# A change to a kernel

A Trainium2 kernel in raw Bass. Each change is traced through the code before it is run; then its result is given, and at the end why.

## The inputs

The reference program's inputs, by name, type and shape:

~~~text
r_dense_output: float32 [512, 128]
ids: int32 [512, 26]
tbl_0: float32 [1000, 128]
tbl_1: float32 [1250, 128]
tbl_2: float32 [1250, 128]
tbl_3: float32 [125000, 128]
tbl_4: float32 [1250, 128]
tbl_5: float32 [12500, 128]
tbl_6: float32 [1250, 128]
tbl_7: float32 [12500, 128]
tbl_8: float32 [12500, 128]
tbl_9: float32 [12500, 128]
tbl_10: float32 [12500, 128]
tbl_11: float32 [1250, 128]
tbl_12: float32 [1000, 128]
tbl_13: float32 [12500, 128]
tbl_14: float32 [12500, 128]
tbl_15: float32 [1250, 128]
tbl_16: float32 [1250, 128]
tbl_17: float32 [1000, 128]
tbl_18: float32 [12500, 128]
tbl_19: float32 [1000, 128]
tbl_20: float32 [1250, 128]
tbl_21: float32 [1250, 128]
tbl_22: float32 [1000, 128]
tbl_23: float32 [1000, 128]
tbl_24: float32 [1250, 128]
tbl_25: float32 [1000, 128]
W_top1: float32 [607, 512]
b_top1: float32 [512]
W_top2: float32 [512, 256]
b_top2: float32 [256]
W_top3: float32 [256, 1]
~~~

## The kernel

This version passes the check below.

~~~python
import concourse.bass as bass
from concourse import mybir
from contextlib import ExitStack
BATCH, DIM, TABLES = 512, 128, 26
FIELDS = TABLES + 1
PAIRS = FIELDS * (FIELDS - 1) // 2
HID1, HID2 = 512, 256
P = 128
TILES = BATCH // P
PAD = 32
QUADS = P // PAD
SLOTS = FIELDS - 1
KZ = -(-SLOTS // QUADS)
M1, M2 = HID1 // P, HID2 // P
GROUPS = [[26, 25, 24, 23], [22, 21, 20, 19], [18, 17, 16, 15], [14, 13, 12, 11],
          [10, 9, 8, 7], [6, 5, 4], [3, 2, 1]]
NG = len(GROUPS)
DVE_GROUPS = (NG + 1) // 2
ACT_GROUPS = NG // 2
SETS = 4
PER_SET = P // QUADS // SETS
SET_SAMPLES = P // SETS
def dlrm_tower(nc, dense, ids, tables, w1, b1, w2, b2, w3, out):
    fp32, i32 = mybir.dt.float32, mybir.dt.int32
    ALU, ACT = mybir.AluOpType, mybir.ActivationFunctionType
    ctx = ExitStack()
    with ctx:
        def sb(name, shape, dt=fp32):
            return ctx.enter_context(nc.sbuf_tensor(name, shape, dt))
        def ps(name, shape):
            return ctx.enter_context(nc.psum_tensor(name, shape, fp32))
        def sem(name):
            return ctx.enter_context(nc.semaphore(name))
        ids_sb = sb("ids_sb", [P, TILES, TABLES], i32)
        dense_sb = sb("dense_sb", [P, TILES, DIM])
        rows = sb("rows", [P, FIELDS, DIM])
        rows_last = sb("rows_last", [P, FIELDS, DIM])
        ident = sb("ident", [P, P])
        xT = sb("xT", [DIM, BATCH])
        CT = sb("CT", [DIM, P, PAD])
        Z = sb("Z", [P, KZ, P])
        w1z = sb("w1z", [P, KZ, HID1])
        w1x = sb("w1x", [P, 2, HID1])
        w1s = sb("w1s", [P, HID1])
        w2_sb = sb("w2_sb", [P, M1, HID2])
        w3_sb = sb("w3_sb", [P, M2])
        b1_sb = sb("b1_sb", [P, M1])
        b2_sb = sb("b2_sb", [P, M2])
        h1 = sb("h1", [P, M1, P])
        h2 = sb("h2", [P, M2, P])
        y = sb("y", [1, BATCH])
        pT = [ps(f"pT{i}", [P, 4, P]) for i in range(2)]
        pG = [ps(f"pG{i}", [P, PER_SET, P]) for i in range(2)]
        pH = [ps(f"pH{i}", [P, 4, P]) for i in range(2)]
        pY = pH[0][0:1, 3, :]
        ids_in = sem("ids_in")
        dense_in = sem("dense_in")
        wz_in = sem("wz_in")
        wx_in = sem("wx_in")
        w2_in = sem("w2_in")
        small_in = sem("small_in")
        gathered = [sem(f"gathered{i}") for i in range(NG)]
        gathered_last = [sem(f"gathered_last{i}") for i in range(NG)]
        w1z_zero = sem("w1z_zero")
        ct_zero = sem("ct_zero")
        ident_zero = sem("ident_zero")
        ident_ready = sem("ident_ready")
        w1s_ready = sem("w1s_ready")
        xT_ps = sem("xT_ps")
        xT_ready = sem("xT_ready")
        transposed = sem("transposed")
        ct_x = sem("ct_x")
        ct_dve = sem("ct_dve")
        ct_act = sem("ct_act")
        gram = sem("gram")
        z_dve = sem("z_dve")
        z_act = sem("z_act")
        h1_ps = sem("h1_ps")
        h1_dve = sem("h1_dve")
        h1_act = sem("h1_act")
        h2_ps = sem("h2_ps")
        h2_dve = sem("h2_dve")
        h2_act = sem("h2_act")
        y_ps = sem("y_ps")
        y_ready = sem("y_ready")
        out_done = sem("out_done")
        SMALL = 3
        block = ctx.enter_context(nc.Block())
        @block.sync
        def _(sp):
            sp.dma_start(ids_sb[:, :, :], ids.rearrange("(t p) f -> p t f", p=P)).then_inc(ids_in, 16)
            sp.dma_start(dense_sb[:, :, :], dense.rearrange("(t p) d -> p t d", p=P)).then_inc(dense_in, 16)
            sp.dma_start(w1x[:, 0, :], w1[0:DIM, :]).then_inc(wx_in, 16)
            sp.dma_start(w1x[:, 1, :], w1[DIM + PAIRS:2 * DIM + PAIRS, :]).then_inc(wx_in, 16)
            sp.wait_ge(w1z_zero, 1)
            row = DIM
            for f in range(SLOTS):
                n = SLOTS - f
                p0 = PAD * (f % QUADS) + f + 1
                sp.dma_start(w1z[p0:p0 + n, f // QUADS, :], w1[row:row + n, :]).then_inc(wz_in, 16)
                row += n
            sp.dma_start(w2_sb[:, :, :], w2.rearrange("(m p) n -> p m n", p=P)).then_inc(w2_in, 16)
            with nc.allow_non_contiguous_dma(reason="a few hundred bias and weight words"):
                sp.dma_start(b1_sb[:, :], b1.rearrange("(m p) -> p m", p=P)).then_inc(small_in, 16)
                sp.dma_start(b2_sb[:, :], b2.rearrange("(m p) -> p m", p=P)).then_inc(small_in, 16)
                sp.dma_start(w3_sb[:, :], w3.rearrange("(m p) o -> p (m o)", p=P)).then_inc(small_in, 16)
            sp.wait_ge(y_ready, TILES)
            sp.dma_start(out.rearrange("b o -> o b"), y[:, :]).then_inc(out_done, 16)
            sp.wait_ge(out_done, 16)
        @block.gpsimd
        def _(pool):
            def gather(buf, landed, t, i):
                for f in GROUPS[i]:
                    pool.indirect_dma_start(
                        out=buf[:, f, :], out_offset=None, in_=tables[f - 1][:, :],
                        in_offset=bass.IndirectOffsetOnAxis(ap=ids_sb[:, t, f - 1:f], axis=0)
                    ).then_inc(landed[i], 16)
            pool.memset(ident[:, :], 0.0).then_inc(ident_zero, 1)
            pool.wait_ge(ident_zero, 1)
            pool.affine_select(out=ident[:, :], in_=ident[:, :], compare_op=ALU.not_equal, fill=1.0,
                               base=0, pattern=[[-1, P]], channel_multiplier=1).then_inc(ident_ready, 1)
            pool.wait_ge(ids_in, 16)
            for t in range(TILES - 1):
                for i in range(NG):
                    if t >= 1:
                        pool.wait_ge(transposed, NG * (t - 1) + i + 1)
                    gather(rows, gathered, t, i)
            for i in range(NG):
                gather(rows_last, gathered_last, TILES - 1, i)
        def class_slots(j, slots):
            of_class = [i for i, f in enumerate(slots) if f % QUADS == j]
            return of_class[0], len(of_class)
        def move_blocks(copy, samples, source, slots, q0, products, done):
            width = len(slots)
            for s in samples:
                for j in range(QUADS):
                    first, n = class_slots(j, slots)
                    k0 = slots[first] // QUADS
                    src = source[PAD * s:PAD * (s + 1), 0:products,
                                 s * width + first:s * width + first + QUADS * (n - 1) + 1:QUADS]
                    dst = Z[PAD * j:PAD * (j + 1), k0:k0 + n, q0 * QUADS + s:(q0 + products - 1) * QUADS + s + 1:QUADS]
                    last = copy(dst.rearrange("p k q -> p q k"), src)
            last.then_inc(done, 1)
        def evacuate_group(copy, i, done):
            fields = GROUPS[i]
            n, lo = len(fields), fields[-1]
            copy(CT[:, :, lo:lo + n].rearrange("p b f -> p f b"), pT[i % 2][:, 0:n, :]).then_inc(done, 1)
        PART1 = list(range(QUADS, SLOTS))
        PART2 = list(range(0, QUADS))
        ALL = list(range(SLOTS))
        pG_small = pG[0][:, 0:QUADS, :].rearrange("p q c -> p (q c)").rearrange(
            "p (q c) -> p q c", c=QUADS * QUADS)
        @block.tensor
        def _(pe):
            def transposes(buf, t, i):
                if i == 2:
                    pe.wait_ge(ct_dve, DVE_GROUPS * t + 1)
                elif i >= 2:
                    pe.wait_ge(ct_act if i % 2 else ct_dve,
                               (ACT_GROUPS if i % 2 else DVE_GROUPS) * t + i // 2)
                for n, f in enumerate(sorted(GROUPS[i])):
                    last = nc.tensor.transpose(pT[i % 2][:, n, :], buf[:, f, :], ident[:, :])
                last.then_inc(transposed, 1)
            def products(target, q, slots):
                nc_slots = CT[:, QUADS * q:QUADS * (q + 1), slots[0]:slots[-1] + 1]
                return nc.tensor.matmul(target, CT[:, QUADS * q:QUADS * (q + 1), :].rearrange("p s f -> p (s f)"),
                                        nc_slots, start=True, stop=True)
            def product_sets(t, slots):
                for r in range(SETS):
                    if r >= 2:
                        pe.wait_ge(z_dve, SETS * t + r - 1)
                        pe.wait_ge(z_act, SETS * t + r - 1)
                    for q in range(PER_SET):
                        target = pG[r % 2][:, q, 0:QUADS * len(slots)].rearrange("p (s f) -> p s f", s=QUADS)
                        last = products(target, r * PER_SET + q, slots)
                    last.then_inc(gram, 1)
            def upper_layers(t):
                pe.wait_ge(h1_dve, t + 1)
                pe.wait_ge(h1_act, t + 1)
                for m in range(M2):
                    for k in range(M1):
                        last = nc.tensor.matmul(pH[m][:, 2, :], w2_sb[:, k, m * P:(m + 1) * P], h1[:, k, :],
                                                start=(k == 0), stop=(k == M1 - 1))
                    last.then_inc(h2_ps, 1)
                pe.wait_ge(h2_dve, t + 1)
                pe.wait_ge(h2_act, t + 1)
                for k in range(M2):
                    last = nc.tensor.matmul(pY, w3_sb[:, k:k + 1], h2[:, k, :],
                                            start=(k == 0), stop=(k == M2 - 1))
                last.then_inc(y_ps, 1)
            def layer1_pairs(m, k, start, stop, **kw):
                rows_k = PAD * (min(SLOTS - QUADS * k, QUADS))
                return nc.tensor.matmul(pH[m // 2][:, m % 2, :], w1z[0:rows_k, k, m * P:(m + 1) * P], Z[0:rows_k, k, :],
                                        start=start, stop=stop, **kw)
            pe.wait_ge(ident_ready, 1)
            pe.wait_ge(dense_in, 16)
            for t in range(TILES):
                last = nc.tensor.transpose(pT[1][:, t, :], dense_sb[:, t, :], ident[:, :])
            last.then_inc(xT_ps, 1)
            pe.wait_ge(xT_ready, 1)
            with pe.Fori(0, TILES - 1) as t:
                for i in range(NG):
                    pe.wait_ge(gathered[i], 16 * len(GROUPS[i]) * (t + 1))
                    transposes(rows, t, i)
                pe.wait_ge(ct_x, t + 1)
                pe.wait_ge(ct_dve, DVE_GROUPS * (t + 1))
                pe.wait_ge(ct_act, ACT_GROUPS * (t + 1))
                product_sets(t, ALL)
                pe.wait_ge(wz_in, 16 * SLOTS)
                pe.wait_ge(w1s_ready, 1)
                pe.wait_ge(z_dve, SETS * (t + 1))
                pe.wait_ge(z_act, SETS * (t + 1))
                pe.wait_ge(y_ready, t)
                for m in range(M1):
                    for k in range(KZ):
                        layer1_pairs(m, k, k == 0, False)
                    last = nc.tensor.matmul(pH[m // 2][:, m % 2, :], w1s[:, m * P:(m + 1) * P],
                                            xT[:, bass.ds(t * P, P)], start=False, stop=True)
                    if m % 2:
                        last.then_inc(h1_ps, 1)
                pe.wait_ge(w2_in, 16)
                pe.wait_ge(small_in, 16 * SMALL)
                upper_layers(t)
            t = TILES - 1
            for i in range(NG - 1):
                pe.wait_ge(gathered_last[i], 16 * len(GROUPS[i]))
                transposes(rows_last, t, i)
            pe.wait_ge(ct_x, t + 1)
            pe.wait_ge(ct_dve, DVE_GROUPS * t + DVE_GROUPS - 1)
            pe.wait_ge(ct_act, ACT_GROUPS * t + ACT_GROUPS)
            product_sets(t, PART1)
            pe.wait_ge(y_ready, t)
            for m in range(M1):
                nc.tensor.matmul(pH[m // 2][:, m % 2, :], w1s[:, m * P:(m + 1) * P], xT[:, t * P:(t + 1) * P],
                                 start=(m % 2 == 0), stop=False, skip_group_check=True)
            pe.wait_ge(gathered_last[NG - 1], 16 * len(GROUPS[NG - 1]))
            transposes(rows_last, t, NG - 1)
            pe.wait_ge(ct_dve, DVE_GROUPS * (t + 1))
            pe.wait_ge(z_dve, SETS * t + 3)
            pe.wait_ge(z_act, SETS * t + 3)
            for q in range(P // QUADS):
                target = pG_small[:, q, :].rearrange("p (s f) -> p s f", s=QUADS)
                last = products(target, q, PART2)
            last.then_inc(gram, 1)
            pe.wait_ge(z_dve, SETS * (t + 1))
            pe.wait_ge(z_act, SETS * (t + 1))
            for m in range(M1):
                for k in range(1, KZ):
                    layer1_pairs(m, k, False, False, skip_group_check=True)
            pe.wait_ge(z_dve, SETS * (t + 1) + 1)
            pe.wait_ge(z_act, SETS * (t + 1) + 1)
            for m in range(M1):
                last = layer1_pairs(m, 0, False, True, skip_group_check=True)
                if m % 2:
                    last.then_inc(h1_ps, 1)
            upper_layers(t)
        @block.scalar
        def _(act):
            def copy(dst, src):
                return nc.scalar.copy(dst, src)
            def hidden(t):
                act.wait_ge(h1_ps, 2 * (t + 1))
                for m in (2, 3):
                    last = nc.scalar.activation(h1[:, m, :], pH[1][:, m % 2, :], ACT.Relu, bias=b1_sb[:, m:m + 1])
                last.then_inc(h1_act, 1)
                act.wait_ge(h2_ps, M2 * (t + 1))
                nc.scalar.activation(h2[:, 1, :], pH[1][:, 2, :], ACT.Relu, bias=b2_sb[:, 1:2]).then_inc(h2_act, 1)
            def fields(t):
                for i in range(1, NG, 2):
                    act.wait_ge(transposed, NG * t + i + 1)
                    evacuate_group(copy, i, ct_act)
            def blocks(t, slots):
                for r in range(SETS):
                    act.wait_ge(gram, SETS * t + r + 1)
                    move_blocks(copy, (2, 3), pG[r % 2], slots, r * PER_SET, PER_SET, z_act)
            act.wait_ge(ct_zero, 1)
            act.wait_ge(small_in, 16 * SMALL)
            with act.Fori(0, TILES - 1) as t:
                fields(t)
                blocks(t, ALL)
                hidden(t)
            t = TILES - 1
            fields(t)
            blocks(t, PART1)
            act.wait_ge(gram, SETS * TILES + 1)
            move_blocks(copy, (2, 3), pG_small, PART2, 0, P // QUADS, z_act)
            hidden(t)
        @block.vector
        def _(dve):
            def copy(dst, src):
                return nc.vector.tensor_copy(dst, src)
            def hidden(t, y_dst):
                dve.wait_ge(h1_ps, 2 * t + 1)
                for m in (0, 1):
                    last = nc.vector.tensor_scalar(h1[:, m, :], pH[0][:, m, :], b1_sb[:, m:m + 1], 0.0,
                                                   ALU.add, ALU.max)
                last.then_inc(h1_dve, 1)
                dve.wait_ge(h2_ps, M2 * t + 1)
                nc.vector.tensor_scalar(h2[:, 0, :], pH[0][:, 2, :], b2_sb[:, 0:1], 0.0,
                                        ALU.add, ALU.max).then_inc(h2_dve, 1)
                dve.wait_ge(y_ps, t + 1)
                nc.vector.tensor_copy(y_dst, pY).then_inc(y_ready, 1)
            def group(t, i):
                dve.wait_ge(transposed, NG * t + i + 1)
                evacuate_group(copy, i, ct_dve)
            def blocks(t, slots):
                for r in range(SETS):
                    dve.wait_ge(gram, SETS * t + r + 1)
                    move_blocks(copy, (0, 1), pG[r % 2], slots, r * PER_SET, PER_SET, z_dve)
            nc.vector.memset(CT[:, :, FIELDS:PAD], 0.0).then_inc(ct_zero, 1)
            nc.vector.memset(w1z[:, :, :], 0.0).then_inc(w1z_zero, 1)
            dve.wait_ge(xT_ps, 1)
            copy(xT[:, :], pT[1][:, :, :].rearrange("p t b -> p (t b)")).then_inc(xT_ready, 1)
            dve.wait_ge(wx_in, 32)
            nc.vector.tensor_tensor(w1s[:, :], w1x[:, 0, :], w1x[:, 1, :], ALU.add).then_inc(w1s_ready, 1)
            dve.wait_ge(xT_ready, 1)
            dve.wait_ge(small_in, 16 * SMALL)
            with dve.Fori(0, TILES - 1) as t:
                copy(CT[:, :, 0:1].rearrange("p b f -> p (b f)"), xT[:, bass.ds(t * P, P)]).then_inc(ct_x, 1)
                for i in range(0, NG, 2):
                    group(t, i)
                blocks(t, ALL)
                hidden(t, y[:, bass.ds(t * P, P)])
            t = TILES - 1
            copy(CT[:, :, 0:1].rearrange("p b f -> p (b f)"), xT[:, t * P:(t + 1) * P]).then_inc(ct_x, 1)
            for i in range(0, NG - 1, 2):
                group(t, i)
            blocks(t, PART1)
            group(t, NG - 1)
            dve.wait_ge(gram, SETS * TILES + 1)
            move_blocks(copy, (0, 1), pG_small, PART2, 0, P // QUADS, z_dve)
            hidden(t, y[:, t * P:(t + 1) * P])
_INS = (["r_dense_output", "ids"] + [f"tbl_{i}" for i in range(TABLES)]
        + ["W_top1", "b_top1", "W_top2", "b_top2", "W_top3"])
def kernel(**inputs):
    import numpy as _np
    import concourse.bacc as _bacc
    from concourse import mybir as _mybir
    from concourse.bass_utils import run_bass_kernel_spmd as _run
    nc = _bacc.Bacc("TRN2", target_bir_lowering=False, num_devices=1)
    arrays, args = {}, []
    for name in _INS:
        a = _np.ascontiguousarray(inputs[name])
        arrays[f"in_{name}_dram"] = a
        args.append(nc.dram_tensor(f"in_{name}_dram", a.shape, _mybir.dt.from_np(a.dtype), kind="ExternalInput").ap())
    out = nc.dram_tensor("out_0_dram", (BATCH, 1), _mybir.dt.float32, kind="ExternalOutput").ap()
    dlrm_tower(nc, args[0], args[1], args[2:2 + TABLES], *args[2 + TABLES:], out)
    r = _run(nc, [arrays], core_ids=[0])
    return r.results[0]["out_0_dram"]
~~~

## The check

Each version is built for the chip and then run in the instruction-level simulator with its race detector on. The run must end, and the outputs must be finite and agree with the reference within bounds. A version can fail by a data race, a semaphore race, a deadlock, NaN or inf, wrong values, a read of memory that it has not written, or a refusal by the build. The simulator fills memory that was never written with NaN and refuses most reads of bytes that still belong to an earlier tile.

## Change 1, to the kernel above

~~~diff
--- before.py
+++ after.py
@@ -12,16 +12,20 @@
 SLOTS = FIELDS - 1
 KZ = -(-SLOTS // QUADS)
 M1, M2 = HID1 // P, HID2 // P
-GROUPS = [[26, 25, 24, 23], [22, 21, 20, 19], [18, 17, 16, 15], [14, 13, 12, 11],
-          [10, 9, 8, 7], [6, 5, 4], [3, 2, 1]]
+ONEHOT = [18, 20, 23, 24, 26]
+NOH = len(ONEHOT)
+OH_ROWS = 1000
+KT = 8
+PT = OH_ROWS // KT
+GROUPS = [[1, 2, 3, 4], [5, 6, 7, 8], [9, 10, 11, 12], [13, 14, 15, 16], [17, 19, 21], [22, 25]]
 NG = len(GROUPS)
-DVE_GROUPS = (NG + 1) // 2
-ACT_GROUPS = NG // 2
+HALF = NG // 2
+GATHERED = [f for group in GROUPS for f in group]
+PLACE = {f: n for n, f in enumerate(GATHERED)}
 SETS = 4
 PER_SET = P // QUADS // SETS
-SET_SAMPLES = P // SETS
-def dlrm_tower(nc, dense, ids, tables, w1, b1, w2, b2, w3, out):
-    fp32, i32 = mybir.dt.float32, mybir.dt.int32
+def dlrm_tower(nc, dense, ids, ids_by_table, tables, w1, b1, w2, b2, w3, out):
+    fp32, i32, bf16, fp16 = mybir.dt.float32, mybir.dt.int32, mybir.dt.bfloat16, mybir.dt.float16
     ALU, ACT = mybir.AluOpType, mybir.ActivationFunctionType
     ctx = ExitStack()
     with ctx:
@@ -33,8 +37,7 @@
             return ctx.enter_context(nc.semaphore(name))
         ids_sb = sb("ids_sb", [P, TILES, TABLES], i32)
         dense_sb = sb("dense_sb", [P, TILES, DIM])
-        rows = sb("rows", [P, FIELDS, DIM])
-        rows_last = sb("rows_last", [P, FIELDS, DIM])
+        rows = [sb(f"rows{i}", [P, len(GATHERED), DIM]) for i in range(2)]
         ident = sb("ident", [P, P])
         xT = sb("xT", [DIM, BATCH])
         CT = sb("CT", [DIM, P, PAD])
@@ -49,27 +52,48 @@
         h1 = sb("h1", [P, M1, P])
         h2 = sb("h2", [P, M2, P])
         y = sb("y", [1, BATCH])
+        tab = sb("tab", [PT, NOH, KT * DIM])
+        rest = sb("rest", [PT, NOH, KT * DIM])
+        idw = sb("idw", [PT, NOH, BATCH], i32)
+        idh = sb("idh", [PT, NOH, BATCH], fp16)
+        row_i = sb("row_i", [PT, KT], i32)
+        row_f = sb("row_f", [PT, KT])
+        onehot = sb("onehot", [PT, NOH, KT, BATCH], bf16)
+        found = sb("found", [DIM, NOH, BATCH])
+        def halves(t):
+            return t[:, :, :].bitcast(bf16).rearrange("p i (n h) -> p i n h", h=2)
+        high, middle, low = halves(tab)[:, :, :, 1], halves(rest)[:, :, :, 1], halves(rest)[:, :, :, 0]
         pT = [ps(f"pT{i}", [P, 4, P]) for i in range(2)]
-        pG = [ps(f"pG{i}", [P, PER_SET, P]) for i in range(2)]
-        pH = [ps(f"pH{i}", [P, 4, P]) for i in range(2)]
+        pS = ps("pS", [P, 6, 4 * P])
+        pG = [pS[:, 2 * i:2 * i + 2, :].rearrange("p b (q c) -> p (b q) c", c=P) for i in range(2)]
+        pH = [pS[:, 4 + i, :].rearrange("p (m c) -> p m c", c=P) for i in range(2)]
         pY = pH[0][0:1, 3, :]
         ids_in = sem("ids_in")
+        idw_in = sem("idw_in")
+        tab_in = [sem(f"tab_in{i}") for i in range(NOH)]
         dense_in = sem("dense_in")
         wz_in = sem("wz_in")
         wx_in = sem("wx_in")
         w2_in = sem("w2_in")
         small_in = sem("small_in")
-        gathered = [sem(f"gathered{i}") for i in range(NG)]
-        gathered_last = [sem(f"gathered_last{i}") for i in range(NG)]
+        gathered = [[sem(f"gathered{b}_{i}") for i in range(NG)] for b in range(2)]
         w1z_zero = sem("w1z_zero")
         ct_zero = sem("ct_zero")
         ident_zero = sem("ident_zero")
         ident_ready = sem("ident_ready")
+        row_i_ready = sem("row_i_ready")
+        row_f_ready = sem("row_f_ready")
+        idh_ready = sem("idh_ready")
+        onehot_ready = sem("onehot_ready")
+        middle_ready = sem("middle_ready")
+        low_ready = sem("low_ready")
+        found_ps = sem("found_ps")
+        found_ready = sem("found_ready")
         w1s_ready = sem("w1s_ready")
         xT_ps = sem("xT_ps")
         xT_ready = sem("xT_ready")
         transposed = sem("transposed")
-        ct_x = sem("ct_x")
+        ct_fixed = sem("ct_fixed")
         ct_dve = sem("ct_dve")
         ct_act = sem("ct_act")
         gram = sem("gram")
@@ -89,7 +113,11 @@
         @block.sync
         def _(sp):
             sp.dma_start(ids_sb[:, :, :], ids.rearrange("(t p) f -> p t f", p=P)).then_inc(ids_in, 16)
-            sp.dma_start(dense_sb[:, :, :], dense.rearrange("(t p) d -> p t d", p=P)).then_inc(dense_in, 16)
+            for i, f in enumerate(ONEHOT):
+                sp.dma_start(idw[:, i, :], ids_by_table[f - 1:f, :].to_broadcast([PT, BATCH])).then_inc(idw_in, 16)
+                sp.dma_start(tab[:, i, :], tables[f - 1].rearrange("(p k) d -> p (k d)", k=KT)).then_inc(tab_in[i], 16)
+                if i == 0:
+                    sp.dma_start(dense_sb[:, :, :], dense.rearrange("(t p) d -> p t d", p=P)).then_inc(dense_in, 16)
             sp.dma_start(w1x[:, 0, :], w1[0:DIM, :]).then_inc(wx_in, 16)
             sp.dma_start(w1x[:, 1, :], w1[DIM + PAIRS:2 * DIM + PAIRS, :]).then_inc(wx_in, 16)
             sp.wait_ge(w1z_zero, 1)
@@ -109,72 +137,104 @@
             sp.wait_ge(out_done, 16)
         @block.gpsimd
         def _(pool):
-            def gather(buf, landed, t, i):
-                for f in GROUPS[i]:
-                    pool.indirect_dma_start(
-                        out=buf[:, f, :], out_offset=None, in_=tables[f - 1][:, :],
-                        in_offset=bass.IndirectOffsetOnAxis(ap=ids_sb[:, t, f - 1:f], axis=0)
-                    ).then_inc(landed[i], 16)
+            pool.iota(row_i[:, :], [[1, KT]], base=0, channel_multiplier=KT).then_inc(row_i_ready, 1)
             pool.memset(ident[:, :], 0.0).then_inc(ident_zero, 1)
             pool.wait_ge(ident_zero, 1)
             pool.affine_select(out=ident[:, :], in_=ident[:, :], compare_op=ALU.not_equal, fill=1.0,
                                base=0, pattern=[[-1, P]], channel_multiplier=1).then_inc(ident_ready, 1)
             pool.wait_ge(ids_in, 16)
-            for t in range(TILES - 1):
+            for t in range(TILES):
                 for i in range(NG):
-                    if t >= 1:
-                        pool.wait_ge(transposed, NG * (t - 1) + i + 1)
-                    gather(rows, gathered, t, i)
-            for i in range(NG):
-                gather(rows_last, gathered_last, TILES - 1, i)
-        def class_slots(j, slots):
-            of_class = [i for i, f in enumerate(slots) if f % QUADS == j]
-            return of_class[0], len(of_class)
-        def move_blocks(copy, samples, source, slots, q0, products, done):
-            width = len(slots)
+                    if t >= 2:
+                        pool.wait_ge(transposed, NG * (t - 2) + i + 1)
+                    for f in GROUPS[i]:
+                        pool.indirect_dma_start(
+                            out=rows[t % 2][:, PLACE[f], :], out_offset=None, in_=tables[f - 1][:, :],
+                            in_offset=bass.IndirectOffsetOnAxis(ap=ids_sb[:, t, f - 1:f], axis=0)
+                        ).then_inc(gathered[t % 2][i], 16)
+        def move_blocks(copy, samples, r, done):
             for s in samples:
                 for j in range(QUADS):
-                    first, n = class_slots(j, slots)
-                    k0 = slots[first] // QUADS
-                    src = source[PAD * s:PAD * (s + 1), 0:products,
-                                 s * width + first:s * width + first + QUADS * (n - 1) + 1:QUADS]
-                    dst = Z[PAD * j:PAD * (j + 1), k0:k0 + n, q0 * QUADS + s:(q0 + products - 1) * QUADS + s + 1:QUADS]
+                    n = (SLOTS - j + QUADS - 1) // QUADS
+                    b = r * PER_SET * QUADS + s
+                    src = pG[r % 2][PAD * s:PAD * (s + 1), :, s * SLOTS + j:s * SLOTS + j + QUADS * (n - 1) + 1:QUADS]
+                    dst = Z[PAD * j:PAD * (j + 1), 0:n, b:b + QUADS * (PER_SET - 1) + 1:QUADS]
                     last = copy(dst.rearrange("p k q -> p q k"), src)
             last.then_inc(done, 1)
         def evacuate_group(copy, i, done):
             fields = GROUPS[i]
-            n, lo = len(fields), fields[-1]
-            copy(CT[:, :, lo:lo + n].rearrange("p b f -> p f b"), pT[i % 2][:, 0:n, :]).then_inc(done, 1)
-        PART1 = list(range(QUADS, SLOTS))
-        PART2 = list(range(0, QUADS))
-        ALL = list(range(SLOTS))
-        pG_small = pG[0][:, 0:QUADS, :].rearrange("p q c -> p (q c)").rearrange(
-            "p (q c) -> p q c", c=QUADS * QUADS)
+            columns = CT[:, :, fields[0]:fields[-1] + 1:fields[1] - fields[0]]
+            copy(columns.rearrange("p b f -> p f b"), pT[i % 2][:, 0:len(fields), :]).then_inc(done, 1)
         @block.tensor
         def _(pe):
-            def transposes(buf, t, i):
-                if i == 2:
-                    pe.wait_ge(ct_dve, DVE_GROUPS * t + 1)
-                elif i >= 2:
-                    pe.wait_ge(ct_act if i % 2 else ct_dve,
-                               (ACT_GROUPS if i % 2 else DVE_GROUPS) * t + i // 2)
-                for n, f in enumerate(sorted(GROUPS[i])):
-                    last = nc.tensor.transpose(pT[i % 2][:, n, :], buf[:, f, :], ident[:, :])
+            def transposes(t, i):
+                pe.wait_ge(gathered[t % 2][i], 16 * len(GROUPS[i]) * (t // 2 + 1))
+                before = HALF * t + i // 2
+                if before:
+                    pe.wait_ge(ct_act if i % 2 else ct_dve, before)
+                for n, f in enumerate(GROUPS[i]):
+                    last = nc.tensor.transpose(pT[i % 2][:, n, :], rows[t % 2][:, PLACE[f], :], ident[:, :])
                 last.then_inc(transposed, 1)
-            def products(target, q, slots):
-                nc_slots = CT[:, QUADS * q:QUADS * (q + 1), slots[0]:slots[-1] + 1]
-                return nc.tensor.matmul(target, CT[:, QUADS * q:QUADS * (q + 1), :].rearrange("p s f -> p (s f)"),
-                                        nc_slots, start=True, stop=True)
-            def product_sets(t, slots):
+            pe.wait_ge(ident_ready, 1)
+            pe.wait_ge(dense_in, 16)
+            for t in range(TILES):
+                last = nc.tensor.transpose(pT[1][:, t, :], dense_sb[:, t, :], ident[:, :])
+            last.then_inc(xT_ps, 1)
+            with pe.Fori(0, NOH) as i:
+                for part, ready in ((high, onehot_ready), (middle, middle_ready), (low, low_ready)):
+                    pe.wait_ge(ready, i + 1)
+                    for k in range(KT):
+                        last = nc.tensor.matmul(
+                            pS[:, bass.ds(i, 1), :].rearrange("p i b -> p (i b)"),
+                            part[:, bass.ds(i, 1), k * DIM:(k + 1) * DIM].rearrange("p i d -> p (i d)"),
+                            onehot[:, bass.ds(i, 1), k, :].rearrange("p i b -> p (i b)"),
+                            start=(part is high and k == 0), stop=(part is low and k == KT - 1))
+                last.then_inc(found_ps, 1)
+            pe.wait_ge(xT_ready, 1)
+            for i in range(NG):
+                transposes(0, i)
+            for t in range(TILES):
+                ahead = [] if t == TILES - 1 else list(range(NG))
+                def next_transposes(n):
+                    for _ in range(min(n, len(ahead))):
+                        transposes(t + 1, ahead.pop(0))
+                pe.wait_ge(ct_fixed, t + 1)
+                pe.wait_ge(ct_dve, HALF * (t + 1))
+                pe.wait_ge(ct_act, HALF * (t + 1))
+                if t == 0:
+                    pe.wait_ge(found_ready, NOH)
                 for r in range(SETS):
                     if r >= 2:
                         pe.wait_ge(z_dve, SETS * t + r - 1)
                         pe.wait_ge(z_act, SETS * t + r - 1)
                     for q in range(PER_SET):
-                        target = pG[r % 2][:, q, 0:QUADS * len(slots)].rearrange("p (s f) -> p s f", s=QUADS)
-                        last = products(target, r * PER_SET + q, slots)
+                        four = slice(QUADS * (r * PER_SET + q), QUADS * (r * PER_SET + q + 1))
+                        last = nc.tensor.matmul(
+                            pG[r % 2][:, q, 0:QUADS * SLOTS].rearrange("p (s f) -> p s f", s=QUADS),
+                            CT[:, four, :].rearrange("p s f -> p (s f)"), CT[:, four, 0:SLOTS],
+                            start=True, stop=True)
                     last.then_inc(gram, 1)
-            def upper_layers(t):
+                next_transposes(2)
+                if t == 0:
+                    pe.wait_ge(wz_in, 16 * SLOTS)
+                    pe.wait_ge(w1s_ready, 1)
+                pe.wait_ge(z_dve, SETS * (t + 1))
+                pe.wait_ge(z_act, SETS * (t + 1))
+                if t >= 1:
+                    pe.wait_ge(y_ready, t)
+                for m in range(M1):
+                    acc, cols = pH[m // 2][:, m % 2, :], slice(m * P, (m + 1) * P)
+                    nc.tensor.matmul(acc, w1s[:, cols], xT[:, t * P:(t + 1) * P], start=True, stop=False)
+                    for k in range(KZ):
+                        used = PAD * min(SLOTS - QUADS * k, QUADS)
+                        last = nc.tensor.matmul(acc, w1z[0:used, k, cols], Z[0:used, k, :],
+                                                start=False, stop=(k == KZ - 1))
+                    if m % 2:
+                        last.then_inc(h1_ps, 1)
+                next_transposes(2)
+                if t == 0:
+                    pe.wait_ge(w2_in, 16)
+                    pe.wait_ge(small_in, 16 * SMALL)
                 pe.wait_ge(h1_dve, t + 1)
                 pe.wait_ge(h1_act, t + 1)
                 for m in range(M2):
@@ -182,155 +242,123 @@
                         last = nc.tensor.matmul(pH[m][:, 2, :], w2_sb[:, k, m * P:(m + 1) * P], h1[:, k, :],
                                                 start=(k == 0), stop=(k == M1 - 1))
                     last.then_inc(h2_ps, 1)
+                next_transposes(1)
                 pe.wait_ge(h2_dve, t + 1)
                 pe.wait_ge(h2_act, t + 1)
                 for k in range(M2):
-                    last = nc.tensor.matmul(pY, w3_sb[:, k:k + 1], h2[:, k, :],
-                                            start=(k == 0), stop=(k == M2 - 1))
+                    last = nc.tensor.matmul(pY, w3_sb[:, k:k + 1], h2[:, k, :], start=(k == 0), stop=(k == M2 - 1))
                 last.then_inc(y_ps, 1)
-            def layer1_pairs(m, k, start, stop, **kw):
-                rows_k = PAD * (min(SLOTS - QUADS * k, QUADS))
-                return nc.tensor.matmul(pH[m // 2][:, m % 2, :], w1z[0:rows_k, k, m * P:(m + 1) * P], Z[0:rows_k, k, :],
-                                        start=start, stop=stop, **kw)
-            pe.wait_ge(ident_ready, 1)
-            pe.wait_ge(dense_in, 16)
-            for t in range(TILES):
-                last = nc.tensor.transpose(pT[1][:, t, :], dense_sb[:, t, :], ident[:, :])
-            last.then_inc(xT_ps, 1)
-            pe.wait_ge(xT_ready, 1)
-            with pe.Fori(0, TILES - 1) as t:
-                for i in range(NG):
-                    pe.wait_ge(gathered[i], 16 * len(GROUPS[i]) * (t + 1))
-                    transposes(rows, t, i)
-                pe.wait_ge(ct_x, t + 1)
-                pe.wait_ge(ct_dve, DVE_GROUPS * (t + 1))
-                pe.wait_ge(ct_act, ACT_GROUPS * (t + 1))
-                product_sets(t, ALL)
-                pe.wait_ge(wz_in, 16 * SLOTS)
-                pe.wait_ge(w1s_ready, 1)
-                pe.wait_ge(z_dve, SETS * (t + 1))
-                pe.wait_ge(z_act, SETS * (t + 1))
-                pe.wait_ge(y_ready, t)
-                for m in range(M1):
-                    for k in range(KZ):
-                        layer1_pairs(m, k, k == 0, False)
-                    last = nc.tensor.matmul(pH[m // 2][:, m % 2, :], w1s[:, m * P:(m + 1) * P],
-                                            xT[:, bass.ds(t * P, P)], start=False, stop=True)
-                    if m % 2:
-                        last.then_inc(h1_ps, 1)
-                pe.wait_ge(w2_in, 16)
-                pe.wait_ge(small_in, 16 * SMALL)
-                upper_layers(t)
-            t = TILES - 1
-            for i in range(NG - 1):
-                pe.wait_ge(gathered_last[i], 16 * len(GROUPS[i]))
-                transposes(rows_last, t, i)
-            pe.wait_ge(ct_x, t + 1)
-            pe.wait_ge(ct_dve, DVE_GROUPS * t + DVE_GROUPS - 1)
-            pe.wait_ge(ct_act, ACT_GROUPS * t + ACT_GROUPS)
-            product_sets(t, PART1)
-            pe.wait_ge(y_ready, t)
-            for m in range(M1):
-                nc.tensor.matmul(pH[m // 2][:, m % 2, :], w1s[:, m * P:(m + 1) * P], xT[:, t * P:(t + 1) * P],
-                                 start=(m % 2 == 0), stop=False, skip_group_check=True)
-            pe.wait_ge(gathered_last[NG - 1], 16 * len(GROUPS[NG - 1]))
-            transposes(rows_last, t, NG - 1)
-            pe.wait_ge(ct_dve, DVE_GROUPS * (t + 1))
-            pe.wait_ge(z_dve, SETS * t + 3)
-            pe.wait_ge(z_act, SETS * t + 3)
-            for q in range(P // QUADS):
-                target = pG_small[:, q, :].rearrange("p (s f) -> p s f", s=QUADS)
-                last = products(target, q, PART2)
-            last.then_inc(gram, 1)
-            pe.wait_ge(z_dve, SETS * (t + 1))
-            pe.wait_ge(z_act, SETS * (t + 1))
-            for m in range(M1):
-                for k in range(1, KZ):
-                    layer1_pairs(m, k, False, False, skip_group_check=True)
-            pe.wait_ge(z_dve, SETS * (t + 1) + 1)
-            pe.wait_ge(z_act, SETS * (t + 1) + 1)
-            for m in range(M1):
-                last = layer1_pairs(m, 0, False, True, skip_group_check=True)
-                if m % 2:
-                    last.then_inc(h1_ps, 1)
-            upper_layers(t)
+                next_transposes(1)
         @block.scalar
         def _(act):
             def copy(dst, src):
                 return nc.scalar.copy(dst, src)
-            def hidden(t):
+            def fixed_fields(t):
+                cols = bass.ds(t * P, P)
+                copy(CT[:, :, 0:1].rearrange("p b f -> p (b f)"), xT[:, cols])
+                for i, f in enumerate(ONEHOT):
+                    last = copy(CT[:, :, f:f + 1].rearrange("p b f -> p (b f)"), found[:, i, cols])
+                last.then_inc(ct_fixed, 1)
+            def group(t, i):
+                act.wait_ge(transposed, NG * t + i + 1)
+                evacuate_group(copy, i, ct_act)
+            def blocks(t):
+                for r in range(SETS):
+                    act.wait_ge(gram, SETS * t + r + 1)
+                    move_blocks(copy, (2, 3), r, z_act)
+            def hidden1(t):
                 act.wait_ge(h1_ps, 2 * (t + 1))
                 for m in (2, 3):
                     last = nc.scalar.activation(h1[:, m, :], pH[1][:, m % 2, :], ACT.Relu, bias=b1_sb[:, m:m + 1])
                 last.then_inc(h1_act, 1)
+            def hidden2(t):
                 act.wait_ge(h2_ps, M2 * (t + 1))
                 nc.scalar.activation(h2[:, 1, :], pH[1][:, 2, :], ACT.Relu, bias=b2_sb[:, 1:2]).then_inc(h2_act, 1)
-            def fields(t):
-                for i in range(1, NG, 2):
-                    act.wait_ge(transposed, NG * t + i + 1)
-                    evacuate_group(copy, i, ct_act)
-            def blocks(t, slots):
-                for r in range(SETS):
-                    act.wait_ge(gram, SETS * t + r + 1)
-                    move_blocks(copy, (2, 3), pG[r % 2], slots, r * PER_SET, PER_SET, z_act)
+            act.wait_ge(idw_in, 16 * NOH)
+            for i in range(NOH):
+                copy(idh[:, i, :], idw[:, i, :]).then_inc(idh_ready, 1)
+            act.wait_ge(xT_ps, 1)
+            copy(xT[:, :], pT[1][:, :, :].rearrange("p t b -> p (t b)")).then_inc(xT_ready, 1)
+            for i in range(NOH):
+                act.wait_ge(found_ps, i + 1)
+                copy(found[:, i, :], pS[:, i, :]).then_inc(found_ready, 1)
             act.wait_ge(ct_zero, 1)
+            act.wait_ge(xT_ready, 1)
+            act.wait_ge(found_ready, NOH)
+            fixed_fields(0)
+            for i in range(1, NG, 2):
+                group(0, i)
             act.wait_ge(small_in, 16 * SMALL)
             with act.Fori(0, TILES - 1) as t:
-                fields(t)
-                blocks(t, ALL)
-                hidden(t)
+                blocks(t)
+                fixed_fields(t + 1)
+                group(t + 1, 1)
+                hidden1(t)
+                group(t + 1, 3)
+                hidden2(t)
+                group(t + 1, 5)
             t = TILES - 1
-            fields(t)
-            blocks(t, PART1)
-            act.wait_ge(gram, SETS * TILES + 1)
-            move_blocks(copy, (2, 3), pG_small, PART2, 0, P // QUADS, z_act)
-            hidden(t)
+            blocks(t)
+            hidden1(t)
+            hidden2(t)
         @block.vector
         def _(dve):
             def copy(dst, src):
                 return nc.vector.tensor_copy(dst, src)
-            def hidden(t, y_dst):
+            def group(t, i):
+                dve.wait_ge(transposed, NG * t + i + 1)
+                evacuate_group(copy, i, ct_dve)
+            def blocks(t):
+                for r in range(SETS):
+                    dve.wait_ge(gram, SETS * t + r + 1)
+                    move_blocks(copy, (0, 1), r, z_dve)
+            def hidden1(t):
                 dve.wait_ge(h1_ps, 2 * t + 1)
                 for m in (0, 1):
                     last = nc.vector.tensor_scalar(h1[:, m, :], pH[0][:, m, :], b1_sb[:, m:m + 1], 0.0,
                                                    ALU.add, ALU.max)
                 last.then_inc(h1_dve, 1)
+            def hidden2(t):
                 dve.wait_ge(h2_ps, M2 * t + 1)
                 nc.vector.tensor_scalar(h2[:, 0, :], pH[0][:, 2, :], b2_sb[:, 0:1], 0.0,
                                         ALU.add, ALU.max).then_inc(h2_dve, 1)
+            def result(t):
                 dve.wait_ge(y_ps, t + 1)
-                nc.vector.tensor_copy(y_dst, pY).then_inc(y_ready, 1)
-            def group(t, i):
-                dve.wait_ge(transposed, NG * t + i + 1)
-                evacuate_group(copy, i, ct_dve)
-            def blocks(t, slots):
-                for r in range(SETS):
-                    dve.wait_ge(gram, SETS * t + r + 1)
-                    move_blocks(copy, (0, 1), pG[r % 2], slots, r * PER_SET, PER_SET, z_dve)
+                nc.vector.tensor_copy(y[:, bass.ds(t * P, P)], pY).then_inc(y_ready, 1)
+            nc.vector.memset(w1z[:, :, :], 0.0).then_inc(w1z_zero, 1)
             nc.vector.memset(CT[:, :, FIELDS:PAD], 0.0).then_inc(ct_zero, 1)
-            nc.vector.memset(w1z[:, :, :], 0.0).then_inc(w1z_zero, 1)
-            dve.wait_ge(xT_ps, 1)
-            copy(xT[:, :], pT[1][:, :, :].rearrange("p t b -> p (t b)")).then_inc(xT_ready, 1)
+            dve.wait_ge(row_i_ready, 1)
+            copy(row_f[:, :], row_i[:, :]).then_inc(row_f_ready, 1)
+            dve.wait_ge(row_f_ready, 1)
+            for i in range(NOH):
+                dve.wait_ge(idh_ready, i + 1)
+                for k in range(KT):
+                    last = nc.vector.tensor_scalar(onehot[:, i, k, :], idh[:, i, :], row_f[:, k:k + 1], None,
+                                                   ALU.is_equal)
+                last.then_inc(onehot_ready, 1)
+                dve.wait_ge(tab_in[i], 16)
+                nc.vector.tensor_tensor(rest[:, i, :], tab[:, i, :], high[:, i, :], ALU.subtract).then_inc(middle_ready, 1)
+                dve.wait_ge(middle_ready, i + 1)
+                nc.vector.tensor_tensor(low[:, i, :], rest[:, i, :], middle[:, i, :], ALU.subtract).then_inc(low_ready, 1)
             dve.wait_ge(wx_in, 32)
             nc.vector.tensor_tensor(w1s[:, :], w1x[:, 0, :], w1x[:, 1, :], ALU.add).then_inc(w1s_ready, 1)
-            dve.wait_ge(xT_ready, 1)
+            for i in range(0, NG, 2):
+                group(0, i)
             dve.wait_ge(small_in, 16 * SMALL)
             with dve.Fori(0, TILES - 1) as t:
-                copy(CT[:, :, 0:1].rearrange("p b f -> p (b f)"), xT[:, bass.ds(t * P, P)]).then_inc(ct_x, 1)
-                for i in range(0, NG, 2):
-                    group(t, i)
-                blocks(t, ALL)
-                hidden(t, y[:, bass.ds(t * P, P)])
+                blocks(t)
+                group(t + 1, 0)
+                hidden1(t)
+                group(t + 1, 2)
+                hidden2(t)
+                group(t + 1, 4)
+                result(t)
             t = TILES - 1
-            copy(CT[:, :, 0:1].rearrange("p b f -> p (b f)"), xT[:, t * P:(t + 1) * P]).then_inc(ct_x, 1)
-            for i in range(0, NG - 1, 2):
-                group(t, i)
-            blocks(t, PART1)
-            group(t, NG - 1)
-            dve.wait_ge(gram, SETS * TILES + 1)
-            move_blocks(copy, (0, 1), pG_small, PART2, 0, P // QUADS, z_dve)
-            hidden(t, y[:, t * P:(t + 1) * P])
-_INS = (["r_dense_output", "ids"] + [f"tbl_{i}" for i in range(TABLES)]
+            blocks(t)
+            hidden1(t)
+            hidden2(t)
+            result(t)
+_INS = (["r_dense_output", "ids", "ids_by_table"] + [f"tbl_{i}" for i in range(TABLES)]
         + ["W_top1", "b_top1", "W_top2", "b_top2", "W_top3"])
 def kernel(**inputs):
     import numpy as _np
@@ -339,11 +367,12 @@
     from concourse.bass_utils import run_bass_kernel_spmd as _run
     nc = _bacc.Bacc("TRN2", target_bir_lowering=False, num_devices=1)
     arrays, args = {}, []
+    inputs["ids_by_table"] = _np.asarray(inputs["ids"]).T
     for name in _INS:
         a = _np.ascontiguousarray(inputs[name])
         arrays[f"in_{name}_dram"] = a
         args.append(nc.dram_tensor(f"in_{name}_dram", a.shape, _mybir.dt.from_np(a.dtype), kind="ExternalInput").ap())
     out = nc.dram_tensor("out_0_dram", (BATCH, 1), _mybir.dt.float32, kind="ExternalOutput").ap()
-    dlrm_tower(nc, args[0], args[1], args[2:2 + TABLES], *args[2 + TABLES:], out)
+    dlrm_tower(nc, *args[:3], args[3:3 + TABLES], *args[3 + TABLES:], out)
     r = _run(nc, [arrays], core_ids=[0])
     return r.results[0]["out_0_dram"]
~~~

### Trace

**Step 1. Hunks in order.**
- Constants: ONEHOT of five tables, PT=125, KT=8. There are six GROUPS holding 21 fields, and HALF=3.
- Buffers: `rows` becomes two buffers of 21 fields. New are tab, rest, idw, idh, row_i, row_f, onehot and found. `halves` gives bf16 views of tab and rest.
- PSUM: pS has six banks, with pG on 0-3 and pH on 4-5.
- Semaphores: idw_in, tab_in[5], the gathered pairs, onehot_ready, middle_ready, low_ready, found_ps, found_ready and ct_fixed.
- SP: adds idw and tab loads.
- Pool: adds iota and gathers into `rows[t % 2]`.
- `move_blocks` and `evacuate_group`: new slices.
- PE: a one-hot lookup loop, then an unrolled tile loop with transposes run ahead.
- ACT and DVE: reordered, with the fixed fields, the one-hot build and the split moved in.
- Host: `ids_by_table`.

**Step 2. Space.** PSUM is pT (2 banks) plus pS (6), which makes 8. SBUF in KiB: rows 21, CT 16, w1z 14, tab 20, rest 20, idw 10, idh 5, onehot 40, found 10, and about 24 for the remainder. That is roughly 180 against about 208 usable, so it fits.

**Step 3. Lookup indices.** `tab[:, i, :]` takes table rows p*8+k, and the iota gives row_i[p,k]=8p+k. The first row is 0 and the last is 124*8+7=999. The fp16 ids are exact below 1000. The comparison yields 0 or 1 in bf16. The matmul contracts 125 partitions, lhsT [125,128] against rhs [125,512], into one bank of 512 fp32. The table heights are printed as 1000, and the constant says 1000.

**Step 4. Splitting.** `high` is the upper half of each fp32. `rest = tab - high` leaves at most 16 significant bits. `middle` takes eight, and `low = rest - middle` fits in bf16. `low` lies in the lower half of the same words of `rest`. Each element is read before its own half is replaced, and at equal pace no later element is damaged. PE may read `middle` while DVE writes `low`. Those are bytes 2-3 against bytes 0-1 of each word, which do not overlap. The sums of three parts stay accurate.

**Step 5. Who orders the table load before PE reads it?** The writer is `sp.dma_start(tab[:, i, :], ...).then_inc(tab_in[i], 16)`. One reader is DVE: `dve.wait_ge(tab_in[i], 16)` and then the first `tensor_tensor`. The other reader is PE, in the `high` part of the loop. Its only wait there is `pe.wait_ge(onehot_ready, i + 1)`, and its matmul reads `part`, a view of tab. No `tab_in` wait appears anywhere in the PE block.

Does onehot_ready carry the load? On DVE the order is:
- wait idh_ready i+1
- eight `is_equal` operations
- `last.then_inc(onehot_ready, 1)`
- only then wait tab_in[i]

Trip i=0: onehot_ready=1 needs idh_ready 1, which needs idw_in 80, plus row_f. PE also holds dense_in 16 and ident_ready. tab_in[0] is in none of these. PE may then read tab[:,0] while its DMA still writes.

Trip i=2: PE has passed low_ready 2, so loads 0 and 1 are covered through DVE. onehot_ready=3 adds no tab_in[2].

Trip i=4: onehot_ready=5 follows low_ready 4, hence tab_in[3]. Load 4 is issued after idw 4, the last load that idw_in counts. Even if queue order were completion order, load 4 would remain uncovered.

Could the idw_in count stand in for the earlier loads? The Trainium skill's DMA page states that completion is not FIFO per issuing engine, and that only a DMA's own full semaphore count shows its data landed. So all five loads are unordered against the `high` matmuls. The `middle` wait comes after those matmuls, too late to protect them.

**Step 6. found and PSUM.** PE fills bank i and increments found_ps. ACT waits i+1 and reads that bank while PE is on bank i+1. pG and pH reuse these banks, and at t=0 `pe.wait_ge(found_ready, NOH)` precedes the first gram matmul. pT[1] is read by ACT for xT, and `pe.wait_ge(xT_ready, 1)` stands before transposes(0, 0). No collision remains here.

**Step 7. Transposes ahead.** The wait is `HALF * t + i // 2`. For t=1: groups 0 and 1 need 3, groups 2 and 3 need 4, groups 4 and 5 need 5. Group 2 needs DVE's group(1,0), which comes after blocks(0), and those grams are already issued. Group 3 needs ACT's group(1,1), also after blocks(0). Group 4 needs group(1,2), after hidden1(0), whose h1_ps was issued earlier. Group 5 needs ACT's group(1,3), also after hidden1(0). result(0) follows group(1,4), which PE transposes before the y matmul. No cycle forms. At t=3 `ahead` is empty and both engines omit the groups.

**Step 8. CT overwrite.** ACT's `fixed_fields(t + 1)` follows blocks(t), whose last wait is gram 4t+4. DVE's group(t+1,0) does the same. All products of t have then finished reading CT. Columns: [17,19,21] slices 17:22:2 and [22,25] slices 22:26:3, both right. Columns 0 plus the ONEHOT five fill the others, and 27-31 are zeroed under ct_zero. ct_fixed reaches t+1 per tile.

**Step 9. Gathers.** t=2 into rows[0] waits transposed i+1, and t=3 into rows[1] waits 6+i+1. PE waits 16*len*(t//2+1), so 1,1,2,2 rounds. The second round's increments come only after the first round's wait has passed, so no wait is met by foreign increments. idw_in 80 is the full total of its five loads.

**Step 10. Z and upper layers.** Class j=0 has n=7 and class j=2 has n=6. The last k uses only 64 rows, so the unwritten blocks are not read. Z is rewritten only after gram of t+1, which PE issues after layer 1 of t. y_ready t guards pH[0], and h2_act guards pH[1].

**Step 11. Weighing.** The one open fault is step 5: the DMA write of tab[:, i, :] against PE's read through `high`, with no path between them on any of the five trips. An ordering detector meets it first, on trip 0, whatever the timing. If the load were really late, the read would meet NaN fill, but that depends on timing, while the missing order does not. The forecast is a data race on `tab`.

Verdict before the run: it fails with a data race (chance of passing: 8 in 100).

### Result

The version failed with a data race.

~~~text
RaceCondition: Single-core race (core 0)
READ(tab) without proper synchronization with prior op WRITE(tab) that updates tab_in4 to 16, but this READ only waited on tab_in4 >= 0. The prior op is SDMA packets on HWDGE queue of SP (qSPDynamicHW) engines 0,1,2,3,4 (#11 on engine 0).
Prior Instruction I-63 :  SP DMACopy out=[dt.float32@tab_set+4096:[[5120, 125], [1, 1024]]] in=[dt.float32@in_tbl_25_dram_set:[[1024, 125], [1, 1024]]] queue=qSPDynamicHW mode=Copy oob_is_err=True cce_op=AluOpType.bypass single_packet=False ant_dge_precooked=True  update:S[tab_in4]+=16
Current Instruction I-409 :  PE Matmult out=[dt.float32@pS_set:R[PE_tmp_407][[3072, 128], [1, 512]]] in=[dt.bfloat16@onehot_set:R[PE_tmp_393][[20480, 125], [1, 512]], dt.bfloat16@tab_set:R[PE_tmp_401][[10240, 125], [2, 128]]] start_tensor_calc=True stop_tensor_calc=False tile_size=(128, 128) tile_position=(0, 0) 
~~~

## Trying a fix

Step 5 found this fault: the PE matmul I-409 reads `tab` through `high` without a wait on `tab_in4`, which load I-63 raises to 16. Waiting on `tab_in[i]` before the `is_equal` operations makes `onehot_ready` carry all five loads; PE's runtime-index loop stays as printed.

~~~diff
--- before.py
+++ after.py
@@ -333,9 +333,9 @@
             for i in range(NOH):
                 dve.wait_ge(idh_ready, i + 1)
+                dve.wait_ge(tab_in[i], 16)
                 for k in range(KT):
                     last = nc.vector.tensor_scalar(onehot[:, i, k, :], idh[:, i, :], row_f[:, k:k + 1], None,
                                                    ALU.is_equal)
                 last.then_inc(onehot_ready, 1)
-                dve.wait_ge(tab_in[i], 16)
                 nc.vector.tensor_tensor(rest[:, i, :], tab[:, i, :], high[:, i, :], ALU.subtract).then_inc(middle_ready, 1)
                 dve.wait_ge(middle_ready, i + 1)
~~~

DVE issues trip i's comparisons only after load i has landed, so `onehot_ready` at i+1 orders PE's `high` read behind the load. No count or space changes. SP waits only for `w1z_zero` before later loads, and DVE raises that before this loop, so no cycle forms. The remaining risk is a hidden fault, chiefly PE reading `middle` while DVE writes the interleaved `low` bytes, or one in the later tile loop. Chance of passing: 85 in 100.

The patched version passed the check.

The run confirms that the moved wait orders every load of `tab` before PE's `high` read, and shows no second fault, `middle` against `low` included; the patched version was not run on a chip. The patch cures the fault. It gives up at most the overlap of trip 4's `is_equal` operations with load 4. Five `tab_in` waits in PE before its `Fori` would serve too, but would hold trip 0 for all the loads.

## Why change 1 failed

From the DMA page of the Trainium skill: a load's data is known to have landed only through the full count of a semaphore ordered after that data. Before the change PE read no `tab`; its gathered rows came behind `pe.wait_ge(gathered[i], 16 * len(GROUPS[i]) * (t + 1))`, a wait in PE itself.

Loads 0 to 3 were likely ordered by accident. The idw and tab loads each span 125 partitions, so k = 5, the same five engines each time. By the same page, a semaphore increment lands after every earlier write of its SDMA engine. Idw load 4 is issued after tab load 3, and `idw_in` at 80 needs it. Nothing counted there follows tab load 4.

On a chip the `high` matmuls could read unlanded bytes too (not run).

The trace in hindsight. The forecast was right. Step 5 decided it: `high` waits only for onehot_ready, which DVE raises before its `tab_in` wait. Its trip 4 is exact.

- Step 5, "all five loads are unordered": false. Idw load 4 follows tab loads 0 to 3 on the same five engines, so idw_in 80 likely covers four; only load 4 is uncovered. Its "PE may then read tab[:,0] while its DMA still writes" falls with it. So does its reading that only a DMA's own full count shows its data landed. The non-FIFO rule bites where the later DMA leaves out engines that the earlier one uses.
- Step 11, "on any of the five trips" and "first, on trip 0": false. The race reported is on load 4, which trip 4 reads. For load 0, dense_in 16, issued after it on all 16 engines, likely serves as cover too.

The failing run does not settle the later steps. The patched version passed with those lines unchanged.

To carry over. When a consumer on another engine gains a second operand, check that it waits on that operand's load itself, or that a semaphore it waits on is raised after that load was awaited. For HWDGE loads, also count the engines k and the issue order before calling earlier loads unordered.
